# A change to a kernel

A Trainium2 kernel in raw Bass. Each change is traced through the code before it is run; then its result is given, and at the end why.

## The inputs

From the reference program:

~~~python
kernel_name = 'mk_macaron_d1_jaxref_r8_2a159a'
~~~

The reference program's inputs, by name, type and shape:

~~~text
L0_attn_xq: float32 [2, 2048, 128]
L0_attn_time_mix_k: float32 [1, 1, 128]
L0_attn_time_mix_v: float32 [1, 1, 128]
L0_attn_time_mix_r: float32 [1, 1, 128]
L0_attn_time_mix_g: float32 [1, 1, 128]
L0_attn_time_decay: float32 [16]
L0_attn_time_faaaa: float32 [16]
L0_attn_W_r: float32 [128, 128]
L0_attn_W_k: float32 [128, 128]
L0_attn_W_v: float32 [128, 128]
L0_attn_W_g: float32 [128, 128]
L0_attn_W_o: float32 [128, 128]
L0_attn_ln_w: float32 [128]
L0_attn_ln_b: float32 [128]
L0_ffn_ln1_g: float32 [128]
L0_ffn_ln1_b: float32 [128]
L0_ffn_attn_w: float32 [128, 128]
L0_ffn_ln2_g: float32 [128]
L0_ffn_ln2_b: float32 [128]
L0_ffn_gate_w: float32 [8, 128]
L0_ffn_gate_proj: float32 [8, 512, 128]
L0_ffn_up_proj: float32 [8, 512, 128]
L0_ffn_down_proj: float32 [8, 128, 512]
~~~

## The kernel

This version passes the check below. Parts that the changes do not touch are left out, as marked.

~~~python
from contextlib import ExitStack
import concourse.bass as bass
from concourse import mybir
F32 = mybir.dt.float32
I32 = mybir.dt.int32
ALU = mybir.AluOpType
ACT = mybir.ActivationFunctionType
AX = mybir.AxisListType.X
P = 128
C = 128
HALVES = 2
SEQ = 2048
T = SEQ // P
GROUP = 4
G = T // GROUP
E = 8
INTER = 512
CH = INTER // P
TOP = 2
HEADS = 16
HD = C // HEADS
HQ = 32 // HD
EPS = 1e-5
XT = (SEQ * TOP + E * (P - 1)) // P
SLOTS = XT * P
FILL = 3
BIG = 3.0e38
DECAY_MAX = 1.0e30
# ... lines 29 to 43 stand in the diff
    def __init__(self, eng, sem, base=0):
        self.eng, self.sem, self.base, self.n = eng, sem, base, 0
    def step(self, ins):
# ... lines 47 to 59 left out
def attention_steps(eng, last, inside, step):
    if not inside:
        return steps(eng, -1, 2, 6, last, 2, step)
    for n in range(-1, max(*inside) + 2):
# ... lines 64 to 66 left out
def known(n):
    return isinstance(n, int)
def macaron(nc, x_in, consts_in, cols_in, rows_in, bonus_in, weights_in, gate_in, wg_in, wu_in, wd_in, out):
    with ExitStack() as ctx:
        def sb(name, shape, dt=F32):
            return ctx.enter_context(nc.sbuf_tensor(name, shape, dt))
        def sem(name):
            return ctx.enter_context(nc.semaphore(name))
        bank = [ctx.enter_context(nc.psum_tensor(f"bank{i}", [P, 512], F32)) for i in range(8)]
        X = sb("X", [P, HALVES * T, C])
        H = sb("H", [P, HALVES * T, C])
        consts = sb("consts", [P, NCONST])
        cols = sb("cols", [P, len(COLS)])
        rows = sb("rows", [P, len(ROWS), C])
        bonus = sb("bonus", [P, HEADS])
# ... lines 82 to 86 left out
        def const(name):
            a, b = CONST[name]
            return consts[:, a:b]
        def col(name):
            i = COLS.index(name)
            return cols[:, i:i + 1]
        def row(name):
            return rows[:, ROWS.index(name), :]
        def weight(name):
            return weights[:, WEIGHTS.index(name), :]
        ident = const("ident")
# ... lines 98 to 126 left out
        slot_e = sb("slot_e", [P, T, E])
        slot_f = sb("slot_f", [P, TOP, T])
        slot = sb("slot", [P, HALVES, TOP, T], I32)
# ... lines 130 to 142 stand in the diff
        zero = Y[:, 0, 0:SLOTS // FILL // P, :]
        wm = sb("wm", [P, HEADS, P])
        negd_col = sb("negd_col", [P, 1])
# ... lines 146 to 149 left out
        w_since = sb("w_since", [P, P])
        w_until = sb("w_until", [P, C])
        amv = sb("amv", [P, HALVES, T, 2])
# ... lines 153 to 179 stand in the diff
        s_x = [sem(f"x_loaded{g}") for g in range(HALVES * G)]
        s_small = sem("small_loaded")
        s_big = sem("expert_weights_loaded")
# ... lines 183 to 207 left out
        s_xp = sem("xs_transposed")
# ... lines 209 to 216 left out
        s_store = [sem(f"y_stored{k}") for k in range(4)]
# ... lines 218 to 224 left out
        s_xn = sem("xn_ready")
        s_xnp = sem("xn_transposed")
# ... lines 227 to 231 left out
        s_rk = sem("rk_ready")
        s_vgp = sem("vg_projected")
        s_vg = sem("vg_ready")
        s_kp = sem("k_rows_projected")
        s_kw = sem("kw_ready")
        s_rx = sem("rx_ready")
        s_sc = sem("scores_done")
        s_att = sem("att_ready")
        s_kv = sem("kv_done")
# ... lines 241 to 257 stand in the diff
        RUNS = [(0, 0), (0, 1), (1, 0), (1, 1)]
        NXT = XT
# ... lines 260 to 265 stand in the diff
            sp.dma_start(cols[:], cols_in).then_inc(s_small, 16)
            sp.dma_start(weights[:], weights_in).then_inc(s_small, 16)
            sp.dma_start(gate[:], gate_in).then_inc(s_small, 16)
            sp.dma_start(rows[:], rows_in).then_inc(s_small, 16)
            sp.dma_start(bonus[:], bonus_in).then_inc(s_small, 16)
            for g in range(HALVES * G):
                sp.dma_start(X[:, g * GROUP:(g + 1) * GROUP, :],
                             x_in[g * GROUP * P:(g + 1) * GROUP * P, :].rearrange("(t p) c -> p t c", p=P)
                             ).then_inc(s_x[g], 16)
            sp.wait_ge(s_zero, 1)
            for h in range(HALVES):
                for q in range(FILL):
                    n = SLOTS // FILL
                    sp.dma_start(slot_rows[h][q * n:(q + 1) * n, :].rearrange("(p a) c -> p a c", p=P),
                                 zero).then_inc(s_filled, 16)
            for dst, src in ((wg, wg_in), (wu, wu_in), (wd, wd_in)):
                sp.dma_start(dst[:], src).then_inc(s_big, 16)
# ... lines 283 to 288 stand in the diff
                    sp.dma_start(xs[:, k, :], slot_rows[half][bass.ds(n * P, P), :]).then_inc(s_load[k], 16)
                def store(n, k):
                    sp.wait_ge(s_yc, n + (base + 1))
                    sp.dma_start(y_rows[half][bass.ds(n * P, P), :], ys[:, k, :]).then_inc(s_store[k], 16)
                def step(n, k):
                    if not known(n) or n < NXT:
# ... lines 295 to 297 left out
                steps(sp, 0, 5, 37, NXT + 4, 4, step)
            for half in range(HALVES):
                for g in range(G):
                    sp.wait_ge(s_comb, (2 + half) * G + g + 1)
                    t = half * T + g * GROUP
                    sp.dma_start(out[t * P:(t + GROUP) * P, :].rearrange("(t p) c -> p t c", p=P),
                                 X[:, t:t + GROUP, :]).then_inc(s_out, 16)
            sp.wait_ge(s_out, 16 * HALVES * G)
# ... lines 306 to 311 stand in the diff
                    pool.wait_ge(s_filled, 16 * FILL * HALVES)
                pool.wait_ge(s_table, run + 1)
                for t in range(T):
                    for k in range(TOP):
                        pool.indirect_dma_start(
                            slot_rows[half], bass.IndirectOffsetOnAxis(slot[:, half, k, t:t + 1], 0),
                            n2[half][:, t, :], None).then_inc(s_scat[half], 16)
            def gather(run):
                layer, half = RUNS[run]
                for k in range(4):
                    pool.wait_ge(s_store[k], 16 * len([n for n in range((run + 1) * NXT) if n % 4 == k]))
                if run:
                    pool.wait_ge(s_comb, run * G)
                for t in range(T):
                    for k in range(TOP):
                        pool.indirect_dma_start(
                            Y[:, k, t, :], None, y_rows[half],
                            bass.IndirectOffsetOnAxis(slot[:, half, k, t:t + 1], 0)
# ... lines 330 to 338 left out
        @block.scalar
        def _(act):
# ... lines 341 to 352 left out
            def roots(m):
                act.wait_ge(s_var, m + 1)
                act.activation(root[:, m % 2], var2[:, m % 2], ACT.Sqrt).then_inc(s_root, 1)
            def n1_out(m, src):
                act.wait_ge(s_n1p, m + 1)
                act.activation(n1T[:, m % 2, :], src[:], ACT.Identity,
                               bias=col("ln1_b"), scale=col("ln1_g")).then_inc(s_n1T, 1)
            def roots2(m):
                act.wait_ge(s_var2, m + 1)
                act.activation(root2[:, m % 2], mv2[:, m % 2, :, 1], ACT.Sqrt).then_inc(s_root2, 1)
            def n2_out(m, src):
                act.wait_ge(s_n2p, m + 1)
                act.activation(n2T[:, m % 2, :], src[:], ACT.Identity,
                               bias=col("ln2_b"), scale=col("ln2_g")).then_inc(s_n2T, 1)
# ... lines 367 to 369 left out
            def experts(run):
                base = run * NXT
                def step(n, k):
                    k2 = (base + k) % 2
                    if not known(n) or n + 1 < NXT:
                        act.wait_ge(s_xp, n + (base + 2))
                        act.activation(xsT[:, 1 - k2, :], bank[0][:, 0:P], ACT.Identity,
                                       bias=col("ln2_b"), scale=col("ln2_g")).then_inc(s_xT, 1)
                    if not known(n) or 0 <= n < NXT:
                        act.wait_ge(s_gu, n + (base + 1))
                        act.activation(sg[:, k2, :], bank[1 + k2][:], ACT.Silu).then_inc(s_sg, 1)
                    if not known(n) or 1 <= n < NXT + 1:
                        act.wait_ge(s_hp, n + base)
                        act.activation(hidT[:, 1 - k2, :], bank[5 + (1 - k2)][:], ACT.Copy).then_inc(s_hT, 1)
                steps(act, -1, LO, HI, NXT, UN, step)
            def tables():
                act.activation(expd_col[:], col("decay"), ACT.Exp)
                act.activation(expd_row[:], row("decay"), ACT.Exp).then_inc(s_tab, 1)
                act.wait_ge(s_tabv, 1)
                act.activation(w_chunk[:], negd_col[:], ACT.Exp, scale=float(P))
                act.activation(w_since[:], const("iota"), ACT.Exp, scale=negd_col[:])
                act.activation(w_until[:], negd_row[:], ACT.Exp, scale=const("left"))
                for h in range(HEADS):
                    ins = act.activation(wm[:, h, :], const("gap"), ACT.Exp, scale=negd_row[:, h * HD:h * HD + 1])
                ins.then_inc(s_tab, 1)
# ... lines 395 to 453 stand in the diff
            act.wait_ge(s_small, 16 * 6)
            fronts()
            tables()
# ... lines 457 to 467 left out
        @block.vector
        def _(dve):
            link = Chain(dve, s_dve)
            def norm_stats(run, s):
# ... lines 472 to 477 left out
                for t in range(GROUP):
                    link.step(dve.bn_stats(bn[:, t, :], X[:, t0 + t, :]))
# ... lines 480 to 483 left out
                link.step(dve.tensor_scalar(var2[:, par, 0, :], mv[:, par, :, 1], EPS, None, ALU.add))
                dve.tensor_scalar(var2[:, par, 1, :], mv[:, par, :, 1], 1.0 + EPS, EPS * EPS,
                                  ALU.mult, ALU.add).then_inc(s_var, 1)
                link.wait()
            def norm_apply(run, s):
# ... lines 489 to 492 left out
                link.step(dve.reciprocal(rstd[:, par], root[:, par]))
# ... lines 494 to 496 left out
                for t in range(GROUP):
                    ins = dve.tensor_scalar(n1[:, par, t, :], X[:, t0 + t, :], mv[:, par, t, 0:1],
                                            rstd[:, par, 1, t:t + 1], ALU.subtract, ALU.mult)
                ins.then_inc(s_n1, 1)
                for t in range(GROUP):
                    link.step(dve.tensor_scalar(H[:, t0 + t, :], X[:, t0 + t, :], mv[:, par, t, 0:1],
                                                rstd[:, par, 0, t:t + 1], ALU.subtract, ALU.mult))
            def add_proj(run, s, src=None):
# ... lines 505 to 511 left out
                dve.tensor_tensor(hg, hg, src[:].rearrange("p (t c) -> p t c", c=C), ALU.add).then_inc(s_h, 1)
# ... lines 513 to 519 left out
                dve.tensor_scalar(mv2[:, par, :, 1], mv2[:, par, :, 1], EPS, None, ALU.add).then_inc(s_var2, 1)
            def norm2_apply(run, s):
# ... lines 522 to 526 left out
                link.step(dve.reciprocal(rstd2[:, par], root2[:, par]))
# ... lines 528 to 530 left out
                for t in range(GROUP):
                    ins = dve.tensor_scalar(n2[half][:, s * GROUP + t, :], H[:, t0 + t, :], mv2[:, par, t, 0:1],
                                            rstd2[:, par, t:t + 1], ALU.subtract, ALU.mult)
# ... lines 534 to 547 left out
            def route_picks(run):
                layer, half = RUNS[run]
                rank = per_expert(const("rank"))
# ... lines 551 to 568 left out
                dve.tensor_tensor(both[:], pick[:, 0], pick[:, 1], ALU.add).then_inc(s_pick, 1)
# ... lines 570 to 574 left out
            def route_slots(run):
# ... lines 576 to 613 left out
                link.step(dve.tensor_scalar(tile_e[:, half], tile_ef[:], float(E - 1), float(INTER),
                                            ALU.min, ALU.mult))
# ... lines 616 to 631 left out
            def experts(run, after=None):
                base = run * NXT
                def step(n, k):
                    k2 = (base + k) % 2
                    if not known(n) or n < NXT:
                        dve.wait_ge(s_sg, n + (base + 1))
                        dve.tensor_tensor(hid[:, k2, :], sg[:, k2, :], bank[3 + k2][:],
                                          ALU.mult).then_inc(s_hid, 1)
                    if not known(n) or n >= 2:
                        j = (base + k - 2) % 4
                        dve.wait_ge(s_y, n + (base - 1))
                        if not known(n) or base + n - 2 >= 4:
                            dve.wait_ge(s_store[j], stored(n, k, base))
                        dve.tensor_copy(ys[:, j, :], bank[7][:, 0:C]).then_inc(s_yc, 1)
                    if after and known(n) and HI <= n < HI + G:
                        after(n - HI)
                steps(dve, 0, LO, HI, NXT + 1, UN, step)
            def combine(run, g):
# ... lines 650 to 652 left out
                xg = X[:, t0:t0 + GROUP, :]
                link.wait()
                link.step(dve.scalar_tensor_tensor(xg, H[:, t0:t0 + GROUP, :], 0.5, xg, ALU.mult, ALU.add))
                link.wait()
                for k in range(TOP):
                    for t in range(GROUP):
                        ins = dve.scalar_tensor_tensor(
                            X[:, t0 + t, :], Y[:, k, g * GROUP + t, :], share[:, half, k, g * GROUP + t:g * GROUP + t + 1],
                            X[:, t0 + t, :], ALU.mult, ALU.add)
# ... lines 662 to 666 left out
            def combine_stats(run, g):
# ... lines 668 to 671 left out
                for t in range(g * GROUP, (g + 1) * GROUP):
                    link.step(dve.bn_stats(abn[:, t, :], X[:, half * T + t, :]))
# ... lines 674 to 676 left out
            def tables():
                dve.wait_ge(s_tab, 1)
                dve.tensor_scalar(negd_col[:], expd_col[:], DECAY_MAX, -1.0, ALU.min, ALU.mult)
                dve.tensor_scalar(negd_row[:], expd_row[:], DECAY_MAX, -1.0, ALU.min, ALU.mult).then_inc(s_tabv, 1)
                dve.wait_ge(s_tab, 2)
                link.step(dve.tensor_tensor(wm[:], wm[:], const("later").unsqueeze(1).broadcast_to([P, HEADS, P]),
                                            ALU.mult))
                link.wait()
                for h in range(HEADS):
                    link.step(dve.scalar_tensor_tensor(wm[:, h, :], ident, bonus[:, h:h + 1], wm[:, h, :],
                                                       ALU.mult, ALU.add))
            def attn_roots(half):
                link.wait()
                dve.tensor_scalar(amv[:, half, :, 1], amv[:, half, :, 1], EPS, None, ALU.add).then_inc(s_avar, 1)
                link.step(dve.memset(state[:, 0, :], 0.0))
                dve.wait_ge(s_aroot, half + 1)
                link.step(dve.reciprocal(arstd[:, half], aroot[:, half]))
                link.wait()
# ... lines 695 to 701 stand in the diff
                        dve.wait_ge(s_sc, n * 8 + (8 * B + 4 * c + q + 1))
# ... lines 703 to 730 stand in the diff
                        dve.wait_ge(s_state, n * 2 + (2 * B + c))
                    dve.tensor_tensor(add[:], bank[5][:, 0:C], const("block"), ALU.mult).then_inc(s_add, 1)
                    dve.wait_ge(s_add, n * 2 + (2 * B + c + 1))
                    if c == 1 or not known(n) or n >= 1:
                        dve.wait_ge(s_av, n * 2 + (2 * B + c))
                    dve.scalar_tensor_tensor(state[:, 1 - c, :], state[:, c, :], w_chunk[:], add[:],
                                             ALU.mult, ALU.add).then_inc(s_state, 1)
                def step(n, p):
                    prep = not known(n) or n + 1 < NQ
                    core = not known(n) or 0 <= n < NQ
                    close = not known(n) or 1 <= n <= NQ
# ... lines 742 to 770 stand in the diff
                        xg = X[:, bass.ds(t0, AG), :]
                        dve.tensor_tensor(xg, xg, bank[7][:, 0:AT].rearrange("p (a c) -> p a c", a=AG),
                                          ALU.add).then_inc(s_xa, 1)
                    if prep:
                        dve.wait_ge(s_XT, n + (B + 2))
                        dve.tensor_tensor(delta[:], xT[:, q, 1:AT + 1], xT[:, q, 0:AT], ALU.subtract).then_inc(s_delta, 1)
                        dve.wait_ge(s_delta, n + (B + 2))
                        if not known(n) or n + B >= 0:
                            dve.wait_ge(s_kp, n + (B + 1))
                        for i, m in enumerate("rkvg"):
                            ins = dve.scalar_tensor_tensor(mix[:, i, :], delta[:], col("mix_" + m), xT[:, q, 0:AT],
                                                           ALU.mult, ALU.add)
                        ins.then_inc(s_mix, 1)
# ... lines 784 to 807 stand in the diff
                                          ALU.mult).then_inc(s_rx, 1)
                        dve.wait_ge(s_kp, n + (B + 2))
                        dve.tensor_tensor(kw[:, q], bank[7][:, 0:AT].rearrange("p (a c) -> p a c", a=AG),
                                          w_until[:].unsqueeze(1).broadcast_to([P, AG, C]), ALU.mult).then_inc(s_kw, 1)
                    if core:
# ... lines 813 to 815 left out
                    if half == 0 and known(n) and NQ - 2 <= n < NQ - 2 + G:
                        combine_stats(1, n - (NQ - 2))
                    if known(n) and n + 1 in inside:
                        if inside[n + 1][0] % 2 == half:
# ... lines 820 to 829 stand in the diff
                    return arstd[:, half, bass.ds(n * AG + (AG + a), 1)]
                attention_steps(dve, NQ + 1, inside, step)
# ... lines 832 to 846 left out
        @block.tensor
        def _(pe):
# ... lines 849 to 875 left out
            def n1_turn(m, dst):
                pe.wait_ge(s_n1, m + 1)
                for t in range(GROUP):
                    mm = pe.transpose(dst[:, t * P:(t + 1) * P], n1[:, m % 2, t, :], ident)
                mm.then_inc(s_n1p, 1)
            def project(m, dst):
                pe.wait_ge(s_n1T, m + 1)
                for t in range(GROUP):
                    mm = pe.matmul(dst[:, t * C:(t + 1) * C], n1T[:, m % 2, t * P:(t + 1) * P],
                                   weight("proj"), start=True, stop=True)
                mm.then_inc(s_proj, 1)
            def n2_turn(m, dst):
                pe.wait_ge(s_n2, m + 1)
                half, s = RUNS[m // G][1], m % G
                for t in range(GROUP):
                    mm = pe.transpose(dst[:, t * P:(t + 1) * P], n2[half][:, s * GROUP + t, :], ident)
                mm.then_inc(s_n2p, 1)
            def gate_logits(m, dst):
                pe.wait_ge(s_n2T, m + 1)
                for t in range(GROUP):
                    mm = pe.matmul(dst[:, t * E:(t + 1) * E], n2T[:, m % 2, t * P:(t + 1) * P],
                                   gate[:], start=True, stop=True)
                mm.then_inc(s_logit, 1)
            def count(run, dst):
                pe.wait_ge(s_pick, run + 1)
                flat = both[:].rearrange("p t e -> p (t e)")
                pe.matmul(dst[:, 0:T * E], const("before"), flat, start=True, stop=True)
                pe.matmul(dst[:, T * E:2 * T * E], const("ones"), flat, start=True, stop=True
                          ).then_inc(s_count, 1)
            def experts(run):
                layer, half = RUNS[run]
                base = run * NXT
# ... lines 908 to 910 left out
                def step(n, k):
                    k2 = (base + k) % 2
                    k4 = (base + k + 1) % 4
                    if not known(n) or n + 1 < NXT:
# ... lines 915 to 920 left out
                        pe.transpose(bank[0][:, 0:P], xs[:, k4, :], ident).then_inc(s_xp, 1)
                    if not known(n) or 0 <= n < NXT:
                        at = pe.value_load(tile_e[0:1, half, bass.ds(n, 1)], min_val=0, max_val=(E - 1) * INTER)
# ... lines 924 to 926 left out
                        pe.matmul(bank[1 + k2][:], xsT[:, k2, :], wg[:, bass.ds(at, INTER)], start=True, stop=True)
                        pe.matmul(bank[3 + k2][:], xsT[:, k2, :], wu[:, bass.ds(at, INTER)], start=True, stop=True
                                  ).then_inc(s_gu, 1)
                    if not known(n) or 1 <= n < NXT + 1:
# ... lines 931 to 933 left out
                        for c in range(CH):
                            mm = pe.transpose(bank[5 + (1 - k2)][:, c * P:(c + 1) * P],
                                              hid[:, 1 - k2, c * P:(c + 1) * P], ident)
                        mm.then_inc(s_hp, 1)
                    if not known(n) or 2 <= n < NXT + 2:
                        at = pe.value_load(tile_e[0:1, half, bass.ds(n - 2, 1)], min_val=0, max_val=(E - 1) * INTER)
# ... lines 940 to 942 left out
                        for c in range(CH):
                            mm = pe.matmul(bank[7][:, 0:C], hidT[:, k2, c * P:(c + 1) * P],
                                           wd[:, bass.ds(at + c * P, C)], start=(c == 0), stop=(c == CH - 1))
                        mm.then_inc(s_y, 1)
                steps(pe, -1, LO, HI, NXT + 1, UN, step)
            def attention(half, inside={}, route={}):
# ... lines 949 to 956 stand in the diff
                                  rx[:, p, c].rearrange("p l i -> p (l i)"),
                                  start=True, stop=True).then_inc(s_sc, 1)
# ... lines 959 to 977 stand in the diff
                    core = not known(n) or 0 <= n < NQ
                    close = not known(n) or 1 <= n <= NQ
# ... lines 980 to 988 stand in the diff
                            pe.wait_ge(s_xa, n + (B - 2))
                        for a in range(AG):
# ... lines 991 to 1005 stand in the diff
                        if kv_read:
                            pe.wait_ge(s_add, kv_read)
# ... lines 1008 to 1010 left out
                    if core:
                        pe.wait_ge(s_kw, n + (B + 1))
                        pe.wait_ge(s_vg, n + (B + 1))
                        if fm is not None:
                            pe.wait_ge(s_n1T, fm + 1)
                        elif known(n) and n - 1 in inside:
                            pe.wait_ge(s_logc, group_no(inside[n - 1]) + 1)
# ... lines 1018 to 1027 left out
                    if prep:
# ... lines 1029 to 1031 left out
                        elif n >= 0:
                            pe.wait_ge(s_kw, n + (B + 1))
                        for i, m in enumerate("rk"):
                            mm = pe.matmul(bank[7][:, i * AT:(i + 1) * AT], weight(m), mix[:, i, :],
# ... lines 1036 to 1049 stand in the diff
                            mm = pe.matmul(bank[7][:, a * C:(a + 1) * C], mix[:, 1, a * P:(a + 1) * P], weight("k"),
                                           start=True, stop=True)
                        mm.then_inc(s_kp, 1)
# ... lines 1053 to 1055 left out
                    if core:
# ... lines 1057 to 1060 left out
                        chunk_kv(n, p, 1)
                        chunk_out(n, p, 1)
                        kv_read = 2 * B + 2 * n + 2 if known(n) else None
# ... lines 1064 to 1078 stand in the diff
            experts(0)
            experts(1)
            attention(0)
# ... lines 1082 to 1084 left out
def _constants():
    import numpy as np
    c = np.zeros((P, NCONST), np.float32)
    p = np.arange(P)
    def put(name, v):
        a, b = CONST[name]
        c[:, a:b] = v
    put("ident", np.eye(P))
    put("before", p[:, None] < p[None, :])
    put("ones", 1.0)
    put("later", p[None, :] > p[:, None])
# ... lines 1096 to 1101 stand in the diff
    put("limit", (P * np.arange(T))[None, :])
    put("tile", np.arange(XT + 1)[None, :])
    return c
def kernel(**inputs):
    import numpy as _np
# ... lines 1107 to 1109 left out
    def get(name):
        return _np.asarray(inputs["L0_" + name])
    ffn, attn = "ffn_", "attn_"
    decay = _np.repeat(get("attn_time_decay"), HD)
    arrays = {
# ... lines 1115 to 1123 stand in the diff
        "wg": get("ffn_gate_proj").transpose(2, 0, 1).reshape(C, E * INTER),
        "wu": get("ffn_up_proj").transpose(2, 0, 1).reshape(C, E * INTER),
        "wd": get("ffn_down_proj").reshape(E, C, CH, P).transpose(3, 0, 2, 1).reshape(P, E * INTER),
# ... lines 1127 to 1129 left out
    for name, a in arrays.items():
        a = _np.ascontiguousarray(a)
# ... lines 1132 to 1136 left out
    return r.results[0]["out_x"].reshape(HALVES, SEQ, C)
~~~

## The check

Each version is built for the chip and then run in the instruction-level simulator with its race detector on. The run must end, and the outputs must be finite and agree with the reference within bounds. A version can fail by a data race, a semaphore race, a deadlock, NaN or inf, wrong values, a read of memory that it has not written, or a refusal by the build. The simulator fills memory that was never written with NaN and refuses most reads of bytes that still belong to an earlier tile.

## Change 1, to the kernel above

~~~diff
--- before.py
+++ after.py
@@ -29,15 +29,17 @@
 AG = 2
 AT = AG * P
 NQ = T // AG
+QUADS = C // 32
+VQ = HQ * (32 + HD)
 CONST = {}
 _at = 0
 for _name, _width in (("ident", P), ("before", P), ("ones", P), ("later", P), ("gap", P), ("iota", P),
-                      ("block", P), ("heads4", HQ), ("left", 1), ("rank", E), ("limit", T), ("tile", XT + 1)):
+                      ("block", P), ("centre", P), ("average", P), ("eps", 1), ("heads4", HQ), ("left", 1), ("rank", E), ("limit", T), ("tile", XT + 1)):
     CONST[_name] = (_at, _at + _width)
     _at += _width
 NCONST = _at
-COLS = ("ln1_g", "ln1_b", "ln2_g", "ln2_b", "mix_r", "mix_k", "mix_v", "mix_g", "decay")
-ROWS = ("ln_w", "ln_b", "decay")
+COLS = ("ln1_g", "ln1_b", "ln2_g", "ln2_b", "mix_r", "mix_k", "mix_v", "mix_g", "decay", "ln_w", "ln_b")
+ROWS = ("decay",)
 WEIGHTS = ("proj", "r", "k", "v", "g", "o")
 ORD = ("A1", "B1", "A2", "B2")
 class Chain:
@@ -130,13 +132,15 @@
         done_e = sb("done_e", [P, XT + 1, E])
         tile_ef = sb("tile_ef", [P, XT + 1])
         tile_e = sb("tile_e", [P, HALVES, XT + 1], I32)
-        xs = sb("xs", [P, 4, C])
+        slots_io = sb("slots_io", [P, 8 * C])
+        xs = slots_io[:, 0:4 * C].rearrange("p (k c) -> p k c", k=4)
+        ys = slots_io[:, 4 * C:8 * C].rearrange("p (k c) -> p k c", k=4)
+        mix = slots_io[:].rearrange("p (m i) -> p m i", m=4)
         xsT = sb("xsT", [P, 2, P])
         shared = sb("shared", [P, 2 * HEADS * P])
         sg, hid, hidT, n1T = (shared[:, i * 2 * INTER:(i + 1) * 2 * INTER].rearrange("p (b i) -> p b i", b=2)
                          for i in range(4))
         att = shared[:].rearrange("p (b h i) -> p b h i", b=2, h=HEADS)
-        ys = sb("ys", [P, 4, C])
         Y = sb("Y", [P, TOP, T, C])
         n2a = sb("n2a", [P, T, C])
         n2 = (n2a[:], Y[:, 1])
@@ -153,27 +157,23 @@
         abn = sb("abn", [P, T, 6])
         aroot = sb("aroot", [P, HALVES, T])
         arstd = sb("arstd", [P, HALVES, T])
-        xn = sb("xn", [P, 2, AG, C])
+        xn = sb("xn", [P, AG, C])
         xT = sb("xT", [P, 2, AT + 1])
         delta = sb("delta", [P, AT])
-        mix = sb("mix", [P, 4, AT])
-        rT = sb("rT", [P, 2, AG, P])
+        rT = sb("rT", [P, AG, P])
         kz = sb("kz", [P, 2, 4, AT])
         rx = sb("rx", [P, 2, AG, HQ, P])
         rw = sb("rw", [P, 2, AG, P])
         kw = sb("kw", [P, 2, AG, C])
-        vn = sb("vn", [P, 2, AG, C])
-        gn = sb("gn", [P, 2, AG, C])
+        vz = sb("vz", [P, 2, AG, QUADS, VQ])
+        gT = sb("gT", [P, 2, AT])
         state = sb("state", [P, 2, C])
         add = sb("add", [P, C])
-        y8 = sb("y8", [P, 2, AG, C])
-        ysum = sb("ysum", [P, AG * HEADS])
-        yc = sb("yc", [P, AG, C])
-        sq = sb("sq", [P, AG, C])
-        vsum = sb("vsum", [P, AG * HEADS])
-        yroot = sb("yroot", [P, AG * HEADS])
-        yrstd = sb("yrstd", [P, AG * HEADS])
-        z = sb("z", [P, AG, C])
+        yT = sb("yT", [P, AT])
+        yc = sb("yc", [P, AT])
+        sq = sb("sq", [P, AT])
+        yn = sq
+        yroot = sb("yroot", [P, AT])
         zT = sb("zT", [P, AT])
         slot_rows = [nc.dram_tensor(f"slot_rows{h}", (SLOTS, C), F32, kind="Internal").ap() for h in range(HALVES)]
         y_rows = [nc.dram_tensor(f"y_rows{h}", (SLOTS, C), F32, kind="Internal").ap() for h in range(HALVES)]
@@ -241,17 +241,15 @@
         s_add = sem("kv_masked")
         s_state = sem("state_ready")
         s_av = sem("chunk_output_done")
-        s_y8 = sem("chunk_output_copied")
-        s_ysum = sem("head_sums")
-        s_ycen = sem("centred")
+        s_y8 = sem("chunk_outputs_copied")
+        s_vz = sem("v_padding_zeroed")
+        s_cen = sem("centred")
         s_sq = sem("squared")
-        s_vsum = sem("head_square_sums")
         s_yvar = sem("head_variances")
         s_yroot = sem("head_roots")
-        s_gn = sem("group_norm_step")
+        s_yrstd = sem("head_rstd_ready")
+        s_yn = sem("normalized")
         s_z = sem("z_ready")
-        s_zp = sem("z_transposed")
-        s_zT = sem("zT_ready")
         s_o = sem("attn_out_done")
         s_xa = sem("attn_added")
         block = ctx.enter_context(nc.Block())
@@ -260,6 +258,8 @@
         INSIDE = {0: (2, 0), 1: (2, 1), 2: (2, 2), 3: (2, 3), 5: (3, 0), 6: (3, 1), 8: (3, 2), NQ + 2: (3, 3)}
         ROUTE = {4: 2, NQ + 3: 3}
         LO, HI, UN = 3, 35, 4
+        def v_own(q, a):
+            return vz[:, q, a].rearrange("p q (l x) -> p q l x", l=HQ)[:, :, :, 0:HD]
         @block.sync
         def _(sp):
             sp.dma_start(consts[:], consts_in).then_inc(s_small, 16)
@@ -283,6 +283,8 @@
             for run, (layer, half) in enumerate(RUNS):
                 base = run * NXT
                 sp.wait_ge(s_scat[half], 16 * TOP * T * (layer + 1))
+                if run == 2:
+                    sp.wait_ge(s_kp, 2 * NQ)
                 def load(n, k):
                     if not known(n) or base + n >= 4:
                         sp.wait_ge(s_xp, n + (base - 3))
@@ -306,6 +308,7 @@
         @block.gpsimd
         def _(pool):
             pool.memset(zero, 0.0).then_inc(s_zero, 1)
+            pool.memset(vz[:], 0.0).then_inc(s_vz, 1)
             def scatter(run):
                 layer, half = RUNS[run]
                 if layer == 0:
@@ -395,59 +398,56 @@
             def attention(half, inside={}, route={}):
                 B = half * NQ
                 act.wait_ge(s_kz, 1)
+                act.wait_ge(s_vz, 1)
                 act.wait_ge(s_avar, half + 1)
                 act.activation(aroot[:, half], amv[:, half, :, 1], ACT.Sqrt).then_inc(s_aroot, 1)
                 def step(n, p):
-                    if not known(n) or n + 1 < NQ:
-                        q = 1 - p
+                    q = 1 - p
+                    prep = not known(n) or n + 1 < NQ
+                    close = not known(n) or 1 <= n <= NQ
+                    if close:
+                        act.wait_ge(s_cen, n + B)
+                        if not known(n) or n + B >= 2:
+                            act.wait_ge(s_z, n + (B - 1))
+                        act.activation(yc[:], bank[4][:, AT:2 * AT], ACT.Copy)
+                        act.activation(sq[:], bank[4][:, AT:2 * AT], ACT.Square).then_inc(s_sq, 1)
+                        act.wait_ge(s_yvar, n + B)
+                        act.activation(yroot[:], bank[4][:, 0:AT], ACT.Sqrt, bias=const("eps")).then_inc(s_yroot, 1)
+                    if prep:
                         act.wait_ge(s_xnp, n + (B + 2))
                         if known(n) and n == -1:
                             act.activation(xT[:, q, 0:1], consts[:, 0:1], ACT.Copy, scale=0.0)
                         else:
                             act.wait_ge(s_XT, n + (B + 1))
-                            if known(n) and n == 0:
-                                pass
                             act.activation(xT[:, q, 0:1], xT[:, p, AT:AT + 1], ACT.Copy)
                         act.activation(xT[:, q, 1:AT + 1], bank[6][:, 0:AT], ACT.Copy).then_inc(s_XT, 1)
                     if known(n) and n in inside:
                         n1_out(group_no(inside[n]), bank[5])
-                    if not known(n) or 1 <= n <= NQ:
-                        act.wait_ge(s_ycen, n + B)
-                        act.activation(sq[:], yc[:], ACT.Square).then_inc(s_sq, 1)
-                    if not known(n) or 0 <= n < NQ:
-                        act.wait_ge(s_av, n * 2 + (2 * B + 1))
-                        if not known(n) or n >= 2:
-                            act.wait_ge(s_ycen, n + (B - 1))
-                        act.activation(y8[:, p, 0, :], bank[4][:, 0:C], ACT.Copy, scale=1.0 / HD).then_inc(s_y8, 1)
-                    if not known(n) or 1 <= n <= NQ:
-                        act.wait_ge(s_yvar, n + B)
-                        act.activation(yroot[:], vsum[:], ACT.Sqrt).then_inc(s_yroot, 1)
-                    if known(n) and n in inside:
                         roots2(group_no(inside[n]))
                     if known(n) and n in route:
                         top_exp(route[n])
-                    if not known(n) or n + 1 < NQ:
-                        q = 1 - p
+                    if prep:
                         act.wait_ge(s_rkp, n + (B + 2))
-                        act.activation(rT[:, q], bank[7][:, 0:AT].rearrange("p (a t) -> p a t", a=AG), ACT.Copy)
-                        for i in range(4):
+                        if not known(n) or n + B >= 0:
+                            act.wait_ge(s_rx, n + (B + 1))
+                        act.activation(rT[:], bank[7][:, 0:AT].rearrange("p (a t) -> p a t", a=AG), ACT.Copy)
+                        for i in range(QUADS):
                             own = slice(32 * i, 32 * i + 32)
                             ins = act.activation(kz[own, q, i, :], bank[7][own, AT:2 * AT], ACT.Copy)
                         ins.then_inc(s_rk, 1)
                         act.wait_ge(s_vgp, n + (B + 2))
-                        if not known(n) or n >= 1:
+                        if close:
                             act.wait_ge(s_z, n + B)
-                        act.activation(vn[:, q], bank[6][:, 0:AT].rearrange("p (a c) -> p a c", a=AG), ACT.Copy)
-                        act.activation(gn[:, q], bank[6][:, AT:2 * AT].rearrange("p (a c) -> p a c", a=AG),
-                                       ACT.Silu).then_inc(s_vg, 1)
+                        for a in range(AG):
+                            act.activation(v_own(q, a),
+                                           bank[6][:, a * C:(a + 1) * C].rearrange("p (q l d) -> p q l d", l=HQ, d=HD),
+                                           ACT.Copy)
+                        act.activation(gT[:, q], bank[6][:, AT:2 * AT], ACT.Silu).then_inc(s_vg, 1)
                     if known(n) and n in inside:
                         n2_out(group_no(inside[n]), bank[5])
                     if not known(n) or 0 <= n < NQ:
                         act.wait_ge(s_av, n * 2 + (2 * B + 2))
-                        act.activation(y8[:, p, 1, :], bank[4][:, 0:C], ACT.Copy, scale=1.0 / HD).then_inc(s_y8, 1)
-                    if not known(n) or 1 <= n <= NQ:
-                        act.wait_ge(s_zp, n + B)
-                        act.activation(zT[:], bank[6][:, 0:AT], ACT.Copy).then_inc(s_zT, 1)
+                        act.activation(yT[:], bank[4][:, 0:AT], ACT.Copy, scale=1.0 / HD).then_inc(s_y8, 1)
                     if known(n) and n + 1 in inside:
                         roots(group_no(inside[n + 1]))
                 attention_steps(act, NQ, inside, step)
@@ -695,7 +695,10 @@
             def attention(half, inside={}, route={}):
                 B = half * NQ
                 attn_roots(half)
-                def mask(n, p, c, between=None):
+                if half == 0:
+                    for k in range(4):
+                        dve.wait_ge(s_store[k], 16 * len([n for n in range(2 * NXT) if n % 4 == k]))
+                def mask(n, c):
                     if not known(n) or n >= 1:
                         dve.wait_ge(s_av, n * 2 + (2 * B - 1 + c))
                     for q in range(4):
@@ -703,28 +706,16 @@
                         dve.tensor_tensor(att[:, c, 4 * q:4 * q + 4, :],
                                           bank[q][:].rearrange("p (h i) -> p h i", i=P),
                                           wm[:, 4 * q:4 * q + 4, :], ALU.mult).then_inc(s_att, 1)
-                        if between:
-                            between(n, 1 - p, q)
-                def group_norm(n, q, part):
-                    bc_w = row("ln_w").unsqueeze(1).broadcast_to([P, AG, C])
-                    bc_b = row("ln_b").unsqueeze(1).broadcast_to([P, AG, C])
-                    if part == 0:
-                        dve.wait_ge(s_yroot, n + B)
-                        dve.reciprocal(yrstd[:], yroot[:]).then_inc(s_gn, 1)
-                    if part == 1:
-                        dve.wait_ge(s_gn, n * 4 + (4 * B - 3))
-                        if not known(n) or n + B >= 2:
-                            dve.wait_ge(s_zp, n + (B - 1))
-                        dve.tensor_tensor(heads(z[:]), heads(yc[:]), bc(yrstd), ALU.mult).then_inc(s_gn, 1)
-                    if part == 2:
-                        dve.wait_ge(s_gn, n * 4 + (4 * B - 2))
-                        dve.tensor_tensor(z[:], z[:], bc_w, ALU.mult).then_inc(s_gn, 1)
-                    if part == 3:
-                        dve.wait_ge(s_gn, n * 4 + (4 * B - 1))
-                        dve.tensor_tensor(z[:], z[:], bc_b, ALU.add).then_inc(s_gn, 1)
-                        dve.wait_ge(s_gn, n * 4 + 4 * B)
-                        dve.wait_ge(s_vg, n + B)
-                        dve.tensor_tensor(z[:], z[:], gn[:, q], ALU.mult).then_inc(s_z, 1)
+                def group_norm(n, q):
+                    dve.wait_ge(s_yroot, n + B)
+                    dve.reciprocal(yroot[:], yroot[:]).then_inc(s_yrstd, 1)
+                    dve.wait_ge(s_yrstd, n + B)
+                    dve.scalar_tensor_tensor(yn[:], yc[:], col("ln_w"), yroot[:], ALU.mult, ALU.mult).then_inc(s_yn, 1)
+                    dve.wait_ge(s_yn, n + B)
+                    dve.wait_ge(s_vg, n + B)
+                    if not known(n) or n + B >= 2:
+                        dve.wait_ge(s_o, n + (B - 1))
+                    dve.scalar_tensor_tensor(zT[:], yn[:], col("ln_b"), gT[:, q], ALU.add, ALU.mult).then_inc(s_z, 1)
                 def update(n, c):
                     dve.wait_ge(s_kv, n * 2 + (2 * B + c + 1))
                     if c == 1 or not known(n) or n >= 1:
@@ -742,29 +733,21 @@
                     q = 1 - p
                     t1 = n * AG + (half * T + AG)
                     if prep:
-                        if not known(n) or n >= 1:
-                            dve.wait_ge(s_xnp, n + B)
+                        if not known(n) or n + B >= 0:
+                            dve.wait_ge(s_xnp, n + (B + 1))
                         for a in range(AG):
                             if known(n):
                                 tt = (n + 1) * AG + a
                             ins = dve.tensor_scalar(
-                                xn[:, q, a, :], X[:, half * T + tt, :] if known(n) else X[:, bass.ds(t1 + a, 1), :],
+                                xn[:, a, :], X[:, half * T + tt, :] if known(n) else X[:, bass.ds(t1 + a, 1), :],
                                 mean(n, a), rs(n, a), ALU.subtract, ALU.mult)
                         ins.then_inc(s_xn, 1)
                     if known(n) and n - 1 in inside:
                         logits(*inside[n - 1], bank[5])
                     if core:
-                        mask(n, p, 0)
+                        mask(n, 0)
                     if known(n) and n in route:
                         route_picks(route[n])
-                    if close:
-                        dve.wait_ge(s_y8, n * 2 + 2 * B)
-                        dve.tensor_reduce(ysum[:], heads(y8[:, q]), AX, ALU.add).then_inc(s_ysum, 1)
-                        dve.wait_ge(s_ysum, n + B)
-                        if not known(n) or n >= 2:
-                            dve.wait_ge(s_sq, n + (B - 1))
-                        dve.scalar_tensor_tensor(heads(yc[:]), bc(ysum), -1.0 / HD, heads(y8[:, q]),
-                                                 ALU.mult, ALU.add).then_inc(s_ycen, 1)
                     if not known(n) or 2 <= n < NQ + 2:
                         dve.wait_ge(s_o, n + (B - 1))
                         t0 = n * AG + (half * T - 2 * AG)
@@ -784,24 +767,18 @@
                     if core:
                         update(n, 0)
                     if close:
-                        dve.wait_ge(s_sq, n + B)
-                        dve.tensor_reduce(vsum[:], heads(sq[:]), AX, ALU.add).then_inc(s_vsum, 1)
-                        dve.wait_ge(s_vsum, n + B)
-                        dve.tensor_scalar(vsum[:], vsum[:], 1.0 / HD, EPS, ALU.mult, ALU.add).then_inc(s_yvar, 1)
+                        group_norm(n, q)
                     if known(n) and n in inside:
                         add_proj(*inside[n], bank[5])
                     if known(n) and n in route:
                         route_counts(route[n], bank[5])
                     if core:
-                        mask(n, p, 1, group_norm if close else None)
-                    elif close:
-                        for part in range(4):
-                            group_norm(n, q, part)
+                        mask(n, 1)
                     if known(n) and n in inside:
                         norm2_apply(*inside[n])
                     if prep:
                         dve.wait_ge(s_rk, n + (B + 2))
-                        r = rT[:, q]
+                        r = rT[:]
                         for l in range(HQ):
                             dve.tensor_scalar(rx[:, q, :, l, :], r, const("heads4")[:, l:l + 1], None, ALU.mult)
                         dve.tensor_tensor(rw[:, q], r, w_since[:].unsqueeze(1).broadcast_to([P, AG, P]),
@@ -820,10 +797,6 @@
                             dve.wait_ge(s_xa, B + 2 * inside[n + 1][1] + 2)
                         norm_stats(*inside[n + 1])
                         norm_apply(*inside[n + 1])
-                def heads(v):
-                    return v.rearrange("p a (h d) -> p (a h) d", d=HD)
-                def bc(v):
-                    return v[:].unsqueeze(2).broadcast_to([P, AG * HEADS, HD])
                 def mean(n, a):
                     return amv[:, half, bass.ds(n * AG + (AG + a), 1), 0]
                 def rs(n, a):
@@ -949,8 +922,8 @@
                 B = half * NQ
                 if half == 0:
                     pe.wait_ge(s_yc, 2 * NXT)
-                def scores(n, p, c):
-                    for q in range(4):
+                def scores(n, p, c, quads):
+                    for q in quads:
                         if not known(n) or c or n >= 1:
                             pe.wait_ge(s_att, n * 8 + (8 * B + 4 * c + q - 3))
                         pe.matmul(bank[q][:], kz[:, p, q, c * P:(c + 1) * P],
@@ -959,19 +932,22 @@
                 def chunk_kv(n, p, c):
                     if not known(n) or c or n >= 1:
                         pe.wait_ge(s_add, n * 2 + (2 * B + c))
-                    pe.matmul(bank[5][:, 0:C], kw[:, p, c, :], vn[:, p, c, :], start=True, stop=True
+                    pe.matmul(bank[5][:, 0:C], kw[:, p, c, :], v_own(p, c), start=True, stop=True
                               ).then_inc(s_kv, 1)
                 def chunk_out(n, p, c):
+                    if c == 0 and (not known(n) or n >= 1):
+                        pe.wait_ge(s_y8, n + B)
+                        pe.wait_ge(s_yroot, n + B)
                     if not known(n) or c or n >= 1:
-                        pe.wait_ge(s_y8, n * 2 + (2 * B + c))
                         pe.wait_ge(s_state, n * 2 + (2 * B + c))
-                    pe.matmul(bank[4][:, 0:C], rw[:, p, c, :], state[:, c, :], start=True, stop=False,
+                    pe.matmul(bank[4][:, c * P:(c + 1) * P], state[:, c, :], rw[:, p, c, :], start=True, stop=False,
                               skip_group_check=True)
                     pe.wait_ge(s_att, n * 8 + (8 * B + 4 * c + 4))
-                    for h in range(HEADS):
-                        mm = pe.matmul(bank[4][:, h * HD:(h + 1) * HD], att[:, c, h, :],
-                                       vn[:, p, c, h * HD:(h + 1) * HD], start=False, stop=(h == HEADS - 1),
-                                       skip_group_check=True)
+                    for l in range(HQ):
+                        for q in range(QUADS):
+                            mm = pe.matmul(bank[4][32 * q:32 * q + 32, c * P:(c + 1) * P],
+                                           vz[:, p, c, q, 32 * l:32 * l + 32], att[:, c, q * HQ + l, :],
+                                           start=False, stop=(l == HQ - 1), skip_group_check=True)
                     mm.then_inc(s_av, 1)
                 def step(n, p):
                     prep = not known(n) or n + 1 < NQ
@@ -980,9 +956,26 @@
                     q = 1 - p
                     if core:
                         pe.wait_ge(s_rx, n + (B + 1))
-                        scores(n, p, 0)
+                        scores(n, p, 0, (0, 1))
+                    if close:
+                        pe.wait_ge(s_y8, n + B)
+                        pe.matmul(bank[4][:, AT:2 * AT], const("centre"), yT[:], start=True, stop=True
+                                  ).then_inc(s_cen, 1)
+                    if core:
+                        scores(n, p, 0, (2, 3))
+                    if close:
+                        pe.wait_ge(s_sq, n + B)
+                        pe.matmul(bank[4][:, 0:AT], const("average"), sq[:], start=True, stop=True
+                                  ).then_inc(s_yvar, 1)
+                    if prep:
+                        pe.wait_ge(s_xn, n + (B + 2))
+                        if not known(n) or n + B >= 0:
+                            pe.wait_ge(s_vg, n + (B + 1))
+                        for a in range(AG):
+                            mm = pe.transpose(bank[6][:, a * P:(a + 1) * P], xn[:, a, :], ident)
+                        mm.then_inc(s_xnp, 1)
                     if not known(n) or 2 <= n < NQ + 2:
-                        pe.wait_ge(s_zT, n + (B - 1))
+                        pe.wait_ge(s_z, n + (B - 1))
                         if not known(n) or n < NQ:
                             pe.wait_ge(s_kw, n + (B + 1))
                         elif n > NQ:
@@ -991,15 +984,6 @@
                             mm = pe.matmul(bank[7][:, a * C:(a + 1) * C], zT[:, a * P:(a + 1) * P], weight("o"),
                                            start=True, stop=True)
                         mm.then_inc(s_o, 1)
-                    if prep:
-                        pe.wait_ge(s_xn, n + (B + 2))
-                        if not known(n) or n >= 2:
-                            pe.wait_ge(s_zT, n + (B - 1))
-                        elif n >= 0:
-                            pe.wait_ge(s_vg, n + (B + 1))
-                        for a in range(AG):
-                            mm = pe.transpose(bank[6][:, a * P:(a + 1) * P], xn[:, q, a, :], ident)
-                        mm.then_inc(s_xnp, 1)
                     fm = group_no(inside[n]) if known(n) and n in inside else None
                     kv_read = 2 * B + 2 * min(n, NQ) if known(n) else None
                     if fm is not None:
@@ -1036,14 +1020,13 @@
                                            start=True, stop=True)
                         mm.then_inc(s_rkp, 1)
                     if core:
-                        scores(n, p, 1)
+                        scores(n, p, 1, range(QUADS))
                     if prep:
                         pe.wait_ge(s_XT, n + (B + 2))
-                        for i, m in ((2, "v"), (3, "g")):
-                            for a in range(AG):
-                                at = (i - 2) * AT + a * C
-                                mm = pe.matmul(bank[6][:, at:at + C], mix[:, i, a * P:(a + 1) * P], weight(m),
-                                               start=True, stop=True)
+                        for a in range(AG):
+                            pe.matmul(bank[6][:, a * C:(a + 1) * C], mix[:, 2, a * P:(a + 1) * P], weight("v"),
+                                      start=True, stop=True)
+                        mm = pe.matmul(bank[6][:, AT:2 * AT], weight("g"), mix[:, 3, :], start=True, stop=True)
                         mm.then_inc(s_vgp, 1)
                         pe.wait_ge(s_rk, n + (B + 2))
                         for a in range(AG):
@@ -1064,15 +1047,6 @@
                     if fm is not None:
                         pe.wait_ge(s_add, kv_read)
                         gate_logits(fm, bank[5])
-                    if close:
-                        pe.wait_ge(s_z, n + B)
-                        if prep:
-                            pe.wait_ge(s_vg, n + (B + 2))
-                        elif n >= NQ:
-                            pe.wait_ge(s_zT, n + (B - 1))
-                        for a in range(AG):
-                            mm = pe.transpose(bank[6][:, a * P:(a + 1) * P], z[:, a, :], ident)
-                        mm.then_inc(s_zp, 1)
                 attention_steps(pe, NQ + 1, inside, step)
             pe.wait_ge(s_small, 16 * 6)
             fronts()
@@ -1096,6 +1070,9 @@
     put("gap", np.maximum(p[None, :] - p[:, None] - 1, 0))
     put("iota", p[None, :])
     put("block", p[:, None] // HD == p[None, :] // HD)
+    put("centre", np.eye(P) - (p[:, None] // HD == p[None, :] // HD) / HD)
+    put("average", (p[:, None] // HD == p[None, :] // HD) / HD)
+    put("eps", EPS)
     put("heads4", (p[:, None] // HD) % HQ == np.arange(HQ)[None, :])
     put("left", (P - 1 - p)[:, None])
     put("rank", (E - np.arange(E))[None, :])
@@ -1115,9 +1092,9 @@
         "x": get("attn_xq").reshape(HALVES * SEQ, C),
         "consts": _constants(),
         "cols": _np.stack([get("ffn_ln1_g"), get("ffn_ln1_b"), get("ffn_ln2_g"), get("ffn_ln2_b")]
-                          + [get("attn_time_mix_" + m).reshape(C) for m in "rkvg"] + [decay], axis=1),
-        "rows": _np.stack([_np.broadcast_to(v[None, :], (P, C)) for v in
-                           (get("attn_ln_w"), get("attn_ln_b"), decay)], axis=1),
+                          + [get("attn_time_mix_" + m).reshape(C) for m in "rkvg"]
+                          + [decay, get("attn_ln_w"), get("attn_ln_b")], axis=1),
+        "rows": _np.stack([_np.broadcast_to(decay[None, :], (P, C))], axis=1),
         "bonus": _np.broadcast_to(get("attn_time_faaaa")[None, :], (P, HEADS)),
         "weights": _np.stack([get("ffn_attn_w").T] + [get("attn_W_" + m).T for m in "rkvgo"], axis=1),
         "gate": get("ffn_gate_w").T,
~~~

### Trace

1. The hunks in order.
 - Constants: `QUADS` = 4, `VQ` = 4·(32+8) = 160; `centre`, `average`, `eps` join `CONST`; `ln_w`, `ln_b` move from `ROWS` to `COLS`.
 - SBUF: `slots_io` [P,1024] carries `xs`, `ys` and `mix`. `xn` and `rT` become single buffers. `vz`, `gT`, `yT` are new; `yn` aliases `sq`; `z`, `y8` and the sums go.
 - Semaphores: `s_vz`, `s_cen`, `s_yrstd`, `s_yn` in; `s_zp`, `s_zT`, `s_gn` and the sum counters out.
 - SP: run 2 waits `s_kp >= 2*NQ`. Pool: memset of `vz`.
 - ACT: yc, sq, yroot from bank 4; one yT copy per step; v into `vz`, g into `gT`.
 - DVE: `s_store` waits, shorter group norm, new xn wait.
 - PE: scores split, centre and average matmuls into bank 4, column-tiled outputs, transposed g, no z transpose.
 - Host: three constants, cols and rows repacked.

2. Does `slots_io` fit its views? xs takes floats 0..511, ys 512..1023, mix 4·256 = 1024. DVE writes mix first in attention(0). DVE passed `s_y` for every tile of runs 0 and 1, and PE issues the last of those matmuls after all xs transposes; the Trainium skill says matmuls complete in program order. Stores reading ys are closed by `dve.wait_ge(s_store[k], 16 * len(...))`: for 78 stores, counts 20, 20, 19, 19, the full totals. SP issues them without needing attention.

3. Who next overwrites mix? SP loads of run 2. `s_kp` reaches 8+8 = 16 after the last k-row matmul, which follows the rk and vg matmuls in the same prep, so all four planes have been read. SP has nothing to do for attention meanwhile, so the wait cannot form a cycle. ys in run 2 is written by DVE, which itself passed `s_kp, n + (B + 2)`.

4. Is the padded slice right? v_own puts head l at 40l..40l+7. The slice is 32l..32l+31, so its v sits at offset 8l. For l = 3: slice 96..127, v at 120..127, the block of l = 2 at 80..87 outside. For l = 0: slice 0..31, next block at 40. Output partition is 32q+8l+d, head 4q+l, matching `att[:, c, q * HQ + l, :]`. Padding is zeroed by Pool, and ACT waits `s_vz, 1` before its first v copy.

5. Does accumulation survive? The state matmul with start=True covers 128 partitions and 128 columns of bank 4, setting bits in four quadrants. The sixteen start=False matmuls add onto it. Chunk 1's start=True clears the bank's bits only after chunk 0's group is finished. Lhs `state`, rhs `rw` gives [v channel, time]. The Trainium skill's TensorE page allows output starts of 0/32/64/96, and its PSUM tiling note allows column tiles to share a bank; K is 128 throughout, so no two row tiles meet.

6. Bank 4 between engines. At step n PE waits `s_y8, n + B`: ACT increments once per step, so at n = 1, B = 0 the value is 1, group 0 copied. Centre fills 256..511; ACT waits `s_cen, n+B`, reads twice, increments `s_sq`; PE then writes average into 0..255; ACT reads for yroot after `s_yvar`. chunk_out(n,0) waits `s_yroot, n+B`. What of attention(1), n = 0, which has no such wait? PE at n = 9 of attention(0) waited `s_z` 8, which DVE issues after `s_yroot` 8. Ordered.

7. yT: at step n ACT overwrites it after having waited `s_cen, n+B`, so group n-1 was consumed. At n = 0, B = 8, ACT waited `s_cen` 8 at n = 8. yc and sq: `s_z, n+B-1` precedes the writes; at n = 1, B = 8 that is 8. The alias yn over sq is written after `s_yroot`, which follows `s_yvar`, so PE has read sq. yroot is inverted in place, waited through `s_yrstd`, and not rewritten before `s_z`.

8. zT: DVE waits `s_o, n+B-1` before writing. At step 2, value 1 comes from PE's o matmul of step 2, which needs `s_z` 1 from DVE step 1. No cycle. At n = 1, B = 8 the value is 8, the last of attention(0).

9. Bank 7 at n = 8 has neither the `s_kw` branch nor `n > NQ`. The o of step 7 was read by DVE's X add in step 7, and PE waits `s_z` 7, issued later in that DVE step. Closed. At n = 9 it waits `s_xa` 7.

10. Bank 6 lost the z waits with the z transpose. Now transposes wait `s_vg, n+B+1` (n = 0: 1; n = -1, B = 8: 8), and vg matmuls wait `s_XT`. Both ACT readers are covered.

11. Single buffers. xn: `s_xnp, n+B+1`, at n = 0 value 1, the previous transpose. rT: ACT waits `s_rx, n+B+1`; the increment sits on the rw write after all rx writes. gT: group n+1 goes to the slot of group n-1 after `s_z, n+B`; at n = 0, B = 8 ACT has passed `s_avar, 2`, which DVE raises after attention(0). vz: ACT ended the previous step on `s_av` 2n+2B.

12. Cycle check of a middle step, n = 3, B = 0. PE centre needs ACT's step 2 copy, which needs chunk 1 of step 2. ACT's yc needs `s_z` 2 from DVE step 2. PE average, xnp and o follow. DVE mask(3,0) needs the split scores only. DVE group_norm needs `s_yroot` 3, already done, and `s_vg` 3 from ACT step 1. ACT's later `s_z` 3 wait stands after `s_rk`, so PE is not held from k rows. Inside steps keep n1_out before roots2; DVE add_proj comes after group_norm, whose inputs are ready. Bodies of lines 1018-1027 are left out.

13. Numerics: `centre` and `average` are symmetric block matrices; yT is scaled by 1/8 as before; Sqrt with bias eps gives root(var+eps); yn then (yn + ln_b)·gT matches. g transposed as weight.T @ mix gives [c, t], and zT serves as lhsT.

14. Operands: v_own as moving operand is [P,4,4,8] against `bank[5][:, 0:C]`; 128 elements on both sides, strides 160 and 40 merge. Whether the builder compares shapes or counts is not shown. Space: -1024 (xn) -4096 (mix) -1024 (rT) +8192 (vz, gT for vn, gn) -1536 (norm buffers) -1024 (rows) +1028 +8 = +524 bytes; the full total cannot be formed, growth is small.

15. No fault was found. The riskiest accesses are bank 4's rewriting by the next chunk output, closed by `pe.wait_ge(s_yroot, n + B)`, and mix over xs, closed by `sp.wait_ge(s_kp, 2 * NQ)`. A build refusal of the four-dimensional moving operand stays a small risk. The forecast is a pass.

Verdict before the run: it passes the check (chance of passing: 80 in 100).

### Result

The version passed the check.

## Why change 1 passed

A near version failed with a data race:

~~~text
RaceCondition: Single-core race (core 0)
WRITE(slots_io) without proper synchronization with prior op READ(slots_io) which is PE instruction #1846, but this WRITE is only synchronized with PE instructions through #1783. The current op is SDMA packets on HWDGE queue of SP (qSPDynamicHW) engines 0,1,2,3,4,5,6,7,8,9,10,11,12,13,14,15 (#179 on engine 0).
Prior Instruction I-7970 :  PE Matmult wait:S[rk_ready]>=15 out=[dt.float32@bank7_set:[[512, 128], [1, 128]]] in=[dt.float32@weights_set+256:[[768, 128], [1, 128]], dt.float32@slots_io_set+256:[[1024, 128], [1, 128]]] start_tensor_calc=True stop_tensor_calc=True tile_size=(128, 128) tile_position=(0, 0) 
[cut]
~~~

From that version to this one:

~~~diff
--- before.py
+++ after.py
@@ -284,4 +284,6 @@
                 base = run * NXT
                 sp.wait_ge(s_scat[half], 16 * TOP * T * (layer + 1))
+                if run == 2:
+                    sp.wait_ge(s_kp, 2 * NQ)
                 def load(n, k):
                     if not known(n) or base + n >= 4:
~~~

`mix` is a view of the same `slots_io` bytes as `xs` and `ys`. The danger is SP refilling `xs` for run 2 while attention(1) still reads `mix`.

In the near version SP waits only for `s_scat[half]`. `ROUTE = {4: 2, ...}` routes run 2 at step 4 of an attention pass, so its scatters can finish while steps 5 and 6 still use `mix`. That this is attention(1) follows from the count below; the call itself is not printed. The `s_xp` wait in `load` counts only expert transposes: for tile 0 of run 2 it asks for 75 of the 78 already done.

The message names the pair: an SP DMA writing `slots_io`, and PE Matmult I-7970 reading `slots_io` at +256 with weights at +256 into bank 7. That is the k-row matmul on `mix[:, 1, ...]` with `weight("k")`. Its wait `rk_ready>=15` gives n + B + 2 = 15, so B = 8 and n = 5.

`sp.wait_ge(s_kp, 2 * NQ)` asks for 16, the k-row increment of the last prep (n = 6, B = 8). PE issues the r, k, v and g projections before those k rows, and the Trainium skill's TensorE page says matmuls complete in program order, so all four planes are read. The rule comes from the race message and the code.

The trace in hindsight. The forecast was right. Step 3 decided it: `s_kp` counts 8 + 8 = 16, and step 15 named mix over xs with the same line. Recounted and correct are the 78 stores (20, 20, 19, 19), the 40l slices and the +524 bytes.

Step 12 has two false phrases. "needs `s_yroot` 3, already done": ACT raises it within step 3, after `s_yvar` 3. "needs the split scores only": mask(3,0) also waits for `s_av` 5. Neither makes a cycle.

Step 14's doubt about `v_own` as moving operand is settled for this build and simulator. Step 12 left lines 1018-1027 open. A chip run is not run.

To carry over. When buffers of two phases are merged into one allocation, check that the next phase's first DMA write waits for the last read made through the other view, since counters kept for the old separate buffer do not cover it.
